# A change to a kernel

A Trainium2 kernel in raw Bass. Each change is traced through the code before it is run; then its result is given, and at the end why.

## The inputs

The reference program's inputs, by name, type and shape:

~~~text
x: float32 [256, 512]
src: int32 [4096]
dst: int32 [4096]
edge_weight: float32 [4096]
L0_gnn_weight: float32 [512, 512]
L0_gnn_bias: float32 [512]
L0_mix_Wq: float32 [512, 512]
L0_mix_bq: float32 [512]
L0_mix_Wk: float32 [512, 512]
L0_mix_bk: float32 [512]
L0_mix_Wv: float32 [512, 512]
L0_mix_bv: float32 [512]
L0_mix_Wp: float32 [512, 512]
L0_mix_bp: float32 [512]
L0_ffn_r_w1: float32 [512, 128]
L0_ffn_r_b1: float32 [128]
L0_ffn_r_w2: float32 [128, 3]
L0_ffn_r_b2: float32 [3]
L0_ffn_wq0: float32 [512, 512]
L0_ffn_wk0: float32 [512, 512]
L0_ffn_wv0: float32 [512, 512]
L0_ffn_wo0: float32 [512, 512]
L0_ffn_wq1: float32 [512, 512]
L0_ffn_wk1: float32 [512, 256]
L0_ffn_wv1: float32 [512, 256]
L0_ffn_wo1: float32 [512, 512]
L0_ffn_wq2: float32 [512, 512]
L0_ffn_wk2: float32 [512, 64]
L0_ffn_wv2: float32 [512, 64]
L0_ffn_wo2: float32 [512, 512]
L1_gnn_Wm: float32 [512, 256]
L1_gnn_bm: float32 [256]
L1_gnn_W1: float32 [512, 128]
L1_gnn_b1: float32 [128]
L1_gnn_gamma: float32 [128]
L1_gnn_beta: float32 [128]
L1_gnn_W2: float32 [128, 512]
L1_gnn_b2: float32 [512]
L1_mix_Wq: float32 [512, 512]
L1_mix_Wk: float32 [512, 512]
L1_mix_Wv: float32 [512, 512]
L1_mix_Wo: float32 [512, 512]
L1_mix_omega_q: float32 [64, 64]
L1_mix_omega_k: float32 [64, 64]
L1_ffn_router_w1: float32 [128, 512]
L1_ffn_router_b1: float32 [128]
L1_ffn_router_w2: float32 [8, 128]
L1_ffn_router_b2: float32 [8]
L1_ffn_norm_s_w: float32 [512]
L1_ffn_norm_s_b: float32 [512]
L1_ffn_norm_t_w: float32 [512]
L1_ffn_norm_t_b: float32 [512]
L1_ffn_sp_in_w: float32 [4, 1536, 512]
L1_ffn_sp_in_b: float32 [4, 1536]
L1_ffn_sp_out_w: float32 [4, 512, 512]
L1_ffn_sp_out_b: float32 [4, 512]
L1_ffn_tq_w: float32 [4, 512, 512]
L1_ffn_tq_b: float32 [4, 512]
L1_ffn_tk_w: float32 [4, 512, 512]
L1_ffn_tk_b: float32 [4, 512]
L1_ffn_tv_w: float32 [4, 512, 512]
L1_ffn_tv_b: float32 [4, 512]
L1_ffn_tp_w: float32 [4, 512, 512]
L1_ffn_tp_b: float32 [4, 512]
L1_ffn_cross_in_w: float32 [1536, 512]
L1_ffn_cross_in_b: float32 [1536]
L1_ffn_cross_out_w: float32 [512, 512]
L1_ffn_cross_out_b: float32 [512]
L1_ffn_norm_mlp_w: float32 [512]
L1_ffn_norm_mlp_b: float32 [512]
L1_ffn_mlp_w1: float32 [2048, 512]
L1_ffn_mlp_b1: float32 [2048]
L1_ffn_mlp_w2: float32 [512, 2048]
L1_ffn_mlp_b2: float32 [512]
~~~

## The kernel

This version passes the check below. Parts that the changes do not touch are left out, as marked.

~~~python
from contextlib import ExitStack
import numpy as np
import concourse.bass as bass
from concourse import mybir
ALU = mybir.AluOpType
ACT = mybir.ActivationFunctionType
AX = mybir.AxisListType
F32 = mybir.dt.float32
BF16 = mybir.dt.bfloat16
I32 = mybir.dt.int32
F32R = mybir.dt.float32r
P = 128
N = 256
D = 512
H = 8
NT = N // P
DC = D // P
HP = H // 2
# ... lines 19 to 21 left out
EG = 4
GROUPS = EC // EG
DEFERRED = 5
PLAIN_ORDER = [6, 7, 5]
# ... lines 26 to 28 left out
K0, K1 = 3, 4
SMALLEST = 2.0 ** -120
EPS = 1e-5
SCALE = 0.125
MASKED = -1e30
RAW = 19
# ... lines 35 to 100 left out
CANDIDATES, FETCHED = {"ffn_q": K0, "sp_q": K1}, DC
# ... lines 102 to 111 left out
            holds += [len(first) - 1] * wide
            n += wide
    return first, width, holds
RING_AT, RING_WIDTH, RING_HOLDS = ring()
def loads_until(n):
    return sum(RING_HOLDS[m] is not None for m in range(n % RAW, n + 1, RAW))
# ... lines 118 to 123 stand in the diff
LN_IN0, LN_FFN, LN_IN1, LN_GRAPH, LN_X3, LN_Z, LN_MLP = range(7)
def build(nc, x, edges, gate, cols, rows, router_rows, routers, omegas, weights, ffn_w, sp_w, tm_w,
          sp_cols, tm_cols, sp_row, tm_row, out):
    with ExitStack() as ctx:
        def sb(name, shape, dt=F32):
            return ctx.enter_context(nc.sbuf_tensor(name, shape, dt))
        def sem(name):
            return ctx.enter_context(nc.semaphore(name))
        wraw = sb("wraw", [P, RAW, D])
        wh = sb("wh", [P, SPLIT, DC, D], F32R)
        wl = sb("wl", [P, SPLIT, DC, D], F32R)
        rslot = sb("rslot", [P, ROWS, D])
        X = sb("X", [P, NT, D])
        XN = sb("XN", [P, NT, D])
        ZN = sb("ZN", [P, NT, D])
        XT = [sb(f"XT{i}", [P, DC, N], F32R) for i in range(2)]
        with ExitStack() as counting:
            hot_odd = counting.enter_context(nc.sbuf_tensor("hot_odd", [P, EG, 4, N], F32R))
        with ExitStack() as counting:
            hot5 = counting.enter_context(nc.sbuf_tensor("hot5", [P, EG, 4, N], BF16))
# ... lines 144 to 148 left out
        V = sb("V", [P, NT, HP, P + 1])
# ... lines 150 to 177 left out
        dst16 = sb("dst16", [P, 2, EG, N], BF16)
        edge_f = sb("edge_f", [P, 2, EC])
        ew = sb("ew", [P, 4, EC])
        ew16 = sb("ew16", [P, 2, EC], BF16)
        ewr = sb("ewr", [P, 2, EC], F32R)
        gmax = sb("gmax", [P, 4])
# ... lines 184 to 190 stand in the diff
        rowsum = sb("rowsum", [P, NT])
        rsum = sb("rsum", [P, NT])
# ... lines 193 to 199 stand in the diff
        hid_c = sb("hid_c", [P, 1])
        r = sb("r", [1, 64])
        ridx = sb("ridx", [1, 4], I32)
        hotlo5 = big2[:, 512:1024].bitcast(BF16).rearrange("p (c n) -> p c n", c=EG)
        hot6, hot7 = [b[:, :, :].rearrange("p a n -> p (a n)").bitcast(BF16).rearrange("p (c k n) -> p c k n", c=EG, k=4)
                      for b in (PR, PT)]
        hotlo6, hotlo7 = [b[:, :, :].rearrange("p t n -> p (t n)").bitcast(BF16).rearrange("p (c n) -> p c n", c=EG)
                          for b in (attT, att)]
        cnt, adj = XN[:, 0, :].rearrange("p (t n) -> p t n", t=NT), XN[:, 1, :].rearrange("p (t n) -> p t n", t=NT)
        hg = ZN
# ... lines 210 to 228 left out
        raw_loaded = [sem(f"raw_loaded{i}") for i in range(RAW)]
        high_done = sem("high_done")
        low_done = [sem("low_by_pool"), sem("low_by_vector")]
        high_taken = sem("high_taken")
        full_form = sem("full_form")
        split_high = sem("split_high")
        split_low = sem("split_low")
        q_high, q_low, k_high = sem("q_high"), sem("q_low"), sem("k_high")
        row_loaded = [sem(f"row_loaded{i}") for i in range(ROWS)]
        full = [sem(f"bank_full{i}") for i in range(ROTATING)]
        read = [sem(f"bank_read{i}") for i in range(ROTATING)]
        acc_full, acc_read = sem("acc_full"), sem("acc_read")
        x_loaded = [sem(f"x_loaded{t}") for t in range(NT)]
        edges_loaded, params_loaded = sem("edges_loaded"), sem("params_loaded")
        scol_loaded, tcol_loaded = sem("scol_loaded"), sem("tcol_loaded")
        consts = sem("consts")
        gate_max, gate_neg, gate_exp = sem("gate_max"), sem("gate_neg"), sem("gate_exp")
        hots_src, hots_src_by_vector = sem("hots_src"), sem("hots_src_by_vector")
        hots_dst, hots_weighted = sem("hots_dst"), sem("hots_weighted")
        weight_parts = sem("weight_parts")
        hots_plain, hots_scaled = sem("hots_plain"), sem("hots_scaled")
        hots_used, sums_full = sem("hots_used"), sem("sums_full")
# ... lines 251 to 257 stand in the diff
        phi_in, phi_exp, phi_ready = sem("phi_in"), sem("phi_exp"), sem("phi_ready")
        score_max, sums_inverted = sem("score_max"), sem("sums_inverted")
        heads_high = sem("heads_high")
        heads_low = [sem("heads_low_by_vector"), sem("heads_low_by_pool")]
        logit_max, logit_exp, route_ready = sem("logit_max"), sem("logit_exp"), sem("route_ready")
        out_ready, out_stored = sem("out_ready"), sem("out_stored")
        dve_step = sem("dve_step")
        def bank(job):
            return banks[TURN[job][1]]
        def filled(eng, job):
            eng.wait_ge(full[TURN[job][1]], TURN[job][0] + 1)
        def stored(eng, job):
            eng.wait_ge(read[TURN[job][1]], TURN[job][0] + 1)
        def full_of(job):
            return full[TURN[job][1]]
# ... lines 273 to 276 left out
        def low_ready(eng, k):
            if k in LOW_ON_VECTOR:
                eng.wait_ge(low_done[1], LOW_ON_VECTOR.index(k) + 1)
            else:
                eng.wait_ge(low_done[0], LOW_ON_POOL.index(k) + 1)
        def raw(k, choice=None):
            at = RING_AT[k] % RAW
            if RING_WIDTH[k] == 1:
                return wraw[:, at, :]
            return wraw[:, bass.ds(choice + at, 1), :].rearrange("p a n -> p (a n)")
# ... lines 287 to 304 left out
        def column(name, i=0):
            return col[:, COLS[name][0] + i:COLS[name][0] + i + 1]
        def by_pair(ap):
            return ap.rearrange("p (h n) -> p h n", h=HP)
        def token(t):
            return slice(t * P, (t + 1) * P)
# ... lines 311 to 317 left out
        def spread(j):
            return big2[:, j * 512:(j + 1) * 512].rearrange("p (t n) -> p t n", t=NT)
        block = ctx.enter_context(nc.Block())
        @block.sync
        def _(sp):
            for t in range(NT):
                sp.dma_start(X[:, t, :], x[t * P:(t + 1) * P, :]).then_inc(x_loaded[t], 16)
# ... lines 325 to 359 left out
            for w in WEIGHTS:
# ... lines 361 to 380 left out
                if w == "mix_v":
                    sp.dma_start(col[:, :], cols).then_inc(params_loaded, 16)
                if w == "mix_p":
                    sp.dma_start(router_w[:, :, :], routers).then_inc(params_loaded, 16)
                    sp.dma_start(rrow[:, :], router_rows).then_inc(params_loaded, 16)
                    sp.wait_ge(consts, ALL_CONSTS)
                    for i in range(2):
                        for b in range(2):
                            sp.dma_start(omega[64 * b:64 * b + 64, i, 64 * b:64 * b + 64], omegas[i, :, :])\
                              .then_inc(params_loaded, 16)
            for t in range(NT):
                sp.wait_ge(out_ready, t + 1)
                sp.dma_start(out[t * P:(t + 1) * P, :], ZN[:, t, :]).then_inc(out_stored, 16)
            sp.wait_ge(out_stored, 16 * NT)
        @block.tensor
        def _(pe):
            mm, transpose = nc.tensor.matmul, nc.tensor.transpose
            def take(job):
                turn, b = TURN[job]
                if turn:
                    pe.wait_ge(read[b], turn)
                return banks[b]
            def keep_warm(n, ps=acc[0]):
                for _ in range(n):
                    mm(ps[:, 0:P], ident[:, :], ident[:, :], start=True, stop=True)
# ... lines 406 to 414 left out
            def with_low(ps, w, src, t):
                for c in range(DC):
                    last = mm(ps[:, :], src[1][:, c, token(t)], parts(quarter(w, c))[0], start=False, stop=c == DC - 1)
                last.then_inc(full_of(f"{w}.{t}"), 1)
# ... lines 419 to 434 left out
            def turn_tile(prefix, src, n, t):
                pe.wait_ge(ln_out, 2 * n + t + 1)
                ps = take(f"{prefix}.{t}")
                for c in range(DC):
                    last = transpose(ps[:, token(c)], src[:, t, token(c)], ident[:, :])
                last.then_inc(full_of(f"{prefix}.{t}"), 1)
            def to_features(prefix, src, n):
                for t in range(NT):
                    turn_tile(prefix, src, n, t)
# ... lines 444 to 452 left out
            def both_tiles(w, src):
                pss = [take(f"{w}.{t}") for t in range(NT)]
                for c in range(DC + LAG):
# ... lines 456 to 466 left out
                    for t in range(NT):
                        mm(pss[t][:, :], src[0][:, b, token(t)], low, start=False, stop=False)
                        last = mm(pss[t][:, :], src[1][:, b, token(t)], high, start=False, stop=b == DC - 1)
                        if b == DC - 1:
                            last.then_inc(full_of(f"{w}.{t}"), 1)
            def routed_halves(w, src, high, low):
                pss = [take(f"{w}.{j}") for j in range(2)]
                def passes(c, w_part, x_part, begin=False, end=False):
                    for j in range(2):
# ... lines 476 to 479 left out
                        if end:
                            last.then_inc(full_of(f"{w}.{j}"), 1)
# ... lines 482 to 509 left out
            def per_feature(w, src, j, job=None, heads=None):
# ... lines 511 to 516 left out
                features_with_low(ps, w, src, j, range(DC)).then_inc(full_of(job or f"{w}.{j % 2}"), 1)
            def fresh_features(w, jobs, src, high, low):
# ... lines 519 to 528 left out
                for j in range(2):
                    features_with_low(pss[j], w, src, j, (2, 3)).then_inc(full_of(jobs[j]), 1)
            def turn_chunks(prefix, pss, src, n, t):
                pe.wait_ge(ln_out, 2 * n + t + 1)
                for j in range(2):
                    for f in range(2):
                        at = f * N + t * P
                        last = transpose(pss[j][:, at:at + P], src[:, t, token(2 * j + f)], ident[:, :])
                    if t == NT - 1:
                        last.then_inc(full_of(f"{prefix}.{j}"), 1)
# ... lines 539 to 545 left out
            def edge_group(g):
                if g in SOURCES_BY_VECTOR:
                    pe.wait_ge(hots_src_by_vector, SOURCES_BY_VECTOR.index(g) + 1)
                else:
                    pe.wait_ge(hots_src, EG * (g + 1))
                pe.wait_ge(hots_weighted, g + 1)
                h, _ = hots(g)
                for c in range(EG):
                    for t in range(NT):
                        last = mm(acc[t][:, :], h[:, c, 0, token(t)], h[:, c, 2:4, :], start=g == c == 0, stop=False,
                                  skip_group_check=True)
                last.then_inc(hots_used, 1)
            def late_counts():
                ps = take("cnt.late")
                for g in PLAIN_ORDER:
                    pe.wait_ge(hots_plain, PLAIN_ORDER.index(g) + 1)
                    h, _ = hots(g)
                    for c in range(EG):
                        for t in range(NT):
                            last = mm(ps[:, t * N:(t + 1) * N], h[:, c, 0, token(t)], h[:, c, 1, :],
# ... lines 566 to 576 stand in the diff
                if end:
                    last.then_inc(sums_full, 1)
            def linear_sums(name, kphi, first):
                pe.wait_ge(phi_ready, first + 2)
                for i in range(2):
                    ps = take(f"{name}.kv.{i}")
                    for p in range(2):
                        for t in range(NT):
                            last = mm(ps[:, p * (P + 1):(p + 1) * (P + 1)], kphi[:, t, token(2 * i + p)],
                                      V[:, t, 2 * i + p, :], start=t == 0, stop=t == NT - 1)
                    last.then_inc(full_of(f"{name}.kv.{i}"), 1)
            def linear_products(name, qphi, first):
# ... lines 589 to 591 left out
                for n in range(2 * NT):
                    t, i = divmod(n, 2)
                    ps = take(f"{name}.num.{n}")
# ... lines 595 to 598 left out
                    last.then_inc(full_of(f"{name}.num.{n}"), 1)
            def turn_heads(name, t):
# ... lines 601 to 605 left out
                last.then_inc(full_of(f"{name}.oT.{t}"), 1)
# ... lines 607 to 609 left out
            def router_hidden(n):
                pe.wait_ge(params_loaded, 16 * 7)
                if n == 0:
                    pe.wait_ge(pool_read, 3)
                else:
                    stored(pe, "r1.sum")
                ps = take(f"r{n}.hid")
                for c in range(DC):
                    last = mm(ps[:, 0:1], router_w[:, n, token(c)], pool_c[:, c:c + 1], start=c == 0, stop=c == DC - 1)
                last.then_inc(full_of(f"r{n}.hid"), 1)
            def router_logits(n):
                stored(pe, f"r{n}.hid")
                ps = take(f"r{n}.out")
                a, b = COLS[f"r{n}_w2"]
                mm(ps[0:1, 0:b - a], hid_c[:, :], col[:, a:b], start=True, stop=True)\
                    .then_inc(full_of(f"r{n}.out"), 1)
            def attention(name, behind_scores):
                a, causal = ATTENTIONS.index(name), name == "tm"
                def scores(pair):
# ... lines 629 to 639 left out
                    if not causal:
                        for t in range(NT):
                            at, last_tile = slice(t * N, (t + 1) * N), t == NT - 1
                            for q, k in ((0, 0), (0, 1), (1, 0)):
                                for i in range(2):
                                    last = mm(pss[i][:, at], halves_of(QR[q], token(t))[i],
                                              halves_of(KR[k], slice(None))[i], start=t == q == k == 0, stop=q == 1,
                                              skip_group_check=True)
                                    if last_tile and q == 1:
                                        last.then_inc(full_of(f"{name}.s{pair[i]}"), 1)
# ... lines 650 to 654 left out
                    for i in range(2):
# ... lines 656 to 658 left out
                        last.then_inc(full_of(f"{name}.s{pair[i]}"), 1)
                def turn_probs(h):
# ... lines 661 to 664 left out
                    last.then_inc(full_of(f"{name}.t{h}"), 1)
                def values(p):
# ... lines 667 to 671 left out
                    at = p % 2 * N
# ... lines 673 to 681 left out
                def spread_sums(j):
                    pe.wait_ge(sums_inverted, 2 * a + j + 1)
                    ps = take(f"{name}.r{j}")
                    for p in (2 * j, 2 * j + 1):
                        for t in range(NT):
                            at = p % 2 * N + t * P
                            last = transpose(ps[:, at:at + P], spread(j)[:, t, token(p % 2)], ident[:, :])
                    last.then_inc(full_of(f"{name}.r{j}"), 1)
# ... lines 690 to 713 left out
            transpose(take("gateT")[:, 0:P], gmax[:, 0:1].broadcast_to([P, P]), ident[:, :])\
                .then_inc(full_of("gateT"), 1)
# ... lines 716 to 743 left out
            def turn_table(job, table):
                ps = take(job)
                for t in range(NT):
                    for u in range(NT):
                        last = transpose(ps[:, u * N + t * P:u * N + (t + 1) * P], table[:, t, token(u)], ident[:, :])
                last.then_inc(full_of(job), 1)
            high_out(pe, "mix.oT.0")
            projected_0 = take("mix_p.0")
            with_high(projected_0, "mix_p", OT, 0)
# ... lines 753 to 755 left out
            with_low(projected_0, "mix_p", OT, 0)
            per_token("mix_p", OT, 1, "mix.oT")
            pe.wait_ge(adj_ready, 1)
            for u in range(NT):
                stored(pe, f"gnn.{u}")
            for t in range(NT):
                ps = take(f"adj.{t}")
                for u in range(NT):
# ... lines 764 to 774 stand in the diff
                    stored(pe, f"xT1.{t}")
            routed_halves("ffn_q", XT, lambda i: None, turned_whole)
            for j in range(2):
                per_feature("ffn_k", XT, j)
            per_token("ffn_v", XT, 0)
# ... lines 780 to 785 left out
            keep_warm(3)
            turn_tile("xT2", XN, LN_IN1, 0)
            keep_warm(3)
            ps = take("g.feat")
            for t in range(NT):
                high_out(pe, f"xT2.{t}")
                for c in range(DC):
                    for i, part in enumerate(graph_w(c * N, N)):
                        mm(ps[:, t * N:(t + 1) * N], XT[0][:, c, token(t)], part, start=t == c == i == 0, stop=False,
                           skip_group_check=True)
# ... lines 796 to 804 left out
            last.then_inc(full_of("g.feat"), 1)
# ... lines 806 to 809 left out
            for i, table in enumerate((attT, att)):
# ... lines 811 to 815 left out
                last.then_inc(full_of(f"g.msg.{i}"), 1)
# ... lines 817 to 824 left out
            last.then_inc(full_of("g.hid"), 1)
            for j in range(2):
                per_feature("per_q", XT, j)
            pe.wait_ge(ln_out, 2 * LN_GRAPH + 2)
# ... lines 829 to 831 left out
            last.then_inc(full_of("g.zT"), 1)
            for j in range(2):
                stored(pe, f"per_k.{j}")
            for job, lhs in (("kf", K), ("kn", ksq)):
                for t in range(NT):
# ... lines 837 to 843 left out
                    last.then_inc(full_of(f"per.{job}.{t}"), 1)
            for j in range(2):
                stored(pe, f"per_q.{j}")
            for job, rhs in (("qf", Q), ("qn", qsq)):
                for j in range(2):
# ... lines 849 to 852 left out
                    last.then_inc(full_of(f"per.{job}.{j}"), 1)
# ... lines 854 to 858 left out
            for t in range(NT):
                ps = take(f"g.out.{t}")
                three(ps[:, :], of(zT, slice(None), token(t)), graph_w(DC * (N + HID), D), True, False)
                mm(ps[:, :], ones, bias_parts[0], start=False, stop=False)
                mm(ps[:, :], ones, bias_parts[1], start=False, stop=True).then_inc(full_of(f"g.out.{t}"), 1)
            linear_products("per", qphi_p, 4)
            pss = []
            for t in range(NT):
                pe.wait_ge(x_graph, t + 1)
                pss.append(take(f"per_o.{t}"))
                mm(pss[t][:, :], ident[:, :], X[:, t, :], start=True, stop=False)
                turn_heads("per", t)
            for t in range(NT):
                high_out(pe, f"per.oT.{t}")
# ... lines 873 to 893 stand in the diff
                per_feature("sp_k", XT, j)
            per_token("sp_v", XT, 0)
            attention("sp", lambda: per_token("sp_v", XT, 1))
            per_feature("tm_k", XT2, 1)
            per_token("tm_v", XT2, 0)
# ... lines 899 to 908 left out
            keep_warm(8)
            two_chunks("xT4", ZN, LN_MLP)
            keep_warm(3)
# ... lines 912 to 915 left out
            for t in range(NT):
# ... lines 917 to 924 left out
                last.then_inc(full_of(f"down.{t}"), 1)
        @block.vector
        def _(dve):
            v = nc.vector
            steps = [0]
            def link(ins):
                steps[0] += 1
                ins.then_inc(dve_step, 1)
                dve.wait_ge(dve_step, steps[0])
# ... lines 934 to 937 left out
            def ln_stats(n, t, src, width=D):
                link(v.bn_stats(bn[:, t, :], src[:, t, 0:width]))
                link(v.bn_aggr(mv[:, t, :], bn[:, t, :]))
                v.tensor_scalar(ve[:, t:t + 1], mv[:, t, 1:2], EPS, None, ALU.add).then_inc(ln_var, 1)
            def ln_apply(n, t, src, dst, width=D):
                dve.wait_ge(ln_rstd, 2 * n + t + 1)
                v.tensor_scalar(dst[:, t, 0:width], src[:, t, 0:width], mv[:, t, 0:1], rstd[:, t:t + 1],
                                ALU.subtract, ALU.mult).then_inc(ln_out, 1)
            def equal(out, kind, g):
                counted = bank("iota")[:, 0:N].unsqueeze(1).broadcast_to([P, EG, N])
                ends = edge_f[:, kind, g * EG:(g + 1) * EG].unsqueeze(2).broadcast_to([P, EG, N])
                return v.tensor_tensor(out, counted, ends, ALU.is_equal)
            def source_hots(g):
                hots_free(dve, g)
                equal(hots(g)[0][:, :, 0, :], 0, g).then_inc(hots_src_by_vector, 1)
                if g == SOURCES_BY_VECTOR[-1]:
                    dve.wait_ge(hots_src_by_vector, len(SOURCES_BY_VECTOR))
                    dve.wait_ge(hots_dst, DEFERRED)
                    v.tensor_copy(gmax[:, 3:4], gmax[:, 2:3]).then_inc(read_of("iota"), 1)
# ... lines 957 to 960 left out
            def plain_hots(g):
                hots_free(dve, g)
                h, _ = hots(g)
                for c in range(EG):
                    for kind in range(2):
# ... lines 966 to 982 stand in the diff
                v.tensor_tensor(pair[1][:, :, token(t)], bank(job)[:, :].rearrange("p (c n) -> p c n", c=DC),
                                pair[0][:, :, token(t)].bitcast(F32), ALU.subtract).then_inc(read_of(job), 1)
            def chunks(ap, j):
                return ap[:, 2 * j:2 * j + 2, :]
            def by_chunk(job):
                return bank(job)[:, :].rearrange("p (c n) -> p c n", c=2)
            def value_row(t, name):
                job = f"{name}.{t}"
                filled(dve, job)
                v.tensor_tensor(V[:, t, :, 0:P], by_pair(bank(job)[:, :]), by_pair(row_there(name)), ALU.add)\
# ... lines 993 to 1002 left out
            def diagonals(name):
                for i in range(2):
                    job = f"{name}.kv.{i}"
                    filled(dve, job)
                    pairs, sums = slice(2 * i, 2 * i + 2), bank(job)[:, 0:2 * (P + 1)].rearrange("p (h n) -> p h n", h=2)
# ... lines 1008 to 1014 left out
            def linear_out(name, t):
                for n in (2 * t, 2 * t + 1):
# ... lines 1017 to 1019 left out
                    sums = bank(job)[:, 0:2 * (P + 2)].rearrange("p (k n) -> p k n", k=2)
                    inverse = den[:, t, 4 * i:4 * i + 4].rearrange("p (k b) -> p k b", k=2)
                    link(v.reciprocal(inverse, sums[:, :, P:P + 2]))
                    v.tensor_tensor(O[:, t, i * N:(i + 1) * N].rearrange("p (k b d) -> p k b d", k=2, b=2),
                                    sums[:, :, 0:P].rearrange("p k (b d) -> p k b d", b=2),
                                    inverse.unsqueeze(3).broadcast_to([P, 2, 2, 64]), ALU.mult).then_inc(read_of(job), 1)
# ... lines 1026 to 1029 left out
            def pooled():
                v.tensor_tensor(pool_c[:, :], pool_t[:, 0, :], pool_t[:, 1, :], ALU.add).then_inc(pool_read, 1)
            def route(n, k, groups, behind_max=lambda: None):
                w = k * groups
                a, b = (0, K0) if n == 0 else (K0, K0 + 2 * K1)
                lg, pr, hit, at = r[:, 0:w], r[:, 8:8 + w], r[:, 16:16 + w], r[:, 24:24 + groups]
# ... lines 1036 to 1039 left out
                v.tensor_reduce(r[:, 32:33], lg, AX.X, ALU.max, negate=True).then_inc(logit_max, 1)
# ... lines 1041 to 1043 left out
                link(v.tensor_scalar(lg, pr, r[:, 33:34], None, ALU.mult))
                link(v.tensor_reduce(r[:, 26:26 + groups], grouped(lg), AX.X, ALU.max))
                for i in range(groups):
                    last = v.scalar_tensor_tensor(hit[:, i * k:(i + 1) * k], lg[:, i * k:(i + 1) * k],
                                                  r[:, 26 + i:27 + i], desc[:, 4 - k:4], ALU.is_ge, ALU.mult)
                link(last)
                link(v.tensor_reduce(at, grouped(hit), AX.X, ALU.max))
                v.tensor_scalar(ridx[:, 2 * n:2 * n + groups], at, 1.0, -1.0, ALU.max, ALU.add).then_inc(route_ready, 1)
            def spatial_low():
                for j in range(2):
                    job = f"sp_o.{j}"
                    dve.wait_ge(split_high, 5 + j)
                    for f in range(2):
                        c = 2 * j + f
                        last = v.scalar_tensor_tensor(SP[1][:, c, :], bank(job)[:, f * N:(f + 1) * N],
                                                      scol[:, 2 * DC + c:2 * DC + c + 1], SP[0][:, c, :].bitcast(F32),
                                                      ALU.add, ALU.subtract)
                    last.then_inc(read_of(job), 1)
            def attention(name, behind_scores, ahead_of_last=lambda: None, behind_probs=lambda: None):
                a, causal = ATTENTIONS.index(name), name == "tm"
# ... lines 1064 to 1072 stand in the diff
                        ps = bank(f"{name}.s{h}")
                        if causal:
                            v.tensor_reduce(nmax[:, h, 0:1], ps[:, 0:P], AX.X, ALU.max, negate=True)
                            v.tensor_reduce(nmax[:, h, 1:2], ps[:, N:2 * N], AX.X, ALU.max, negate=True)\
                                .then_inc(score_max, 1)
                        else:
                            v.tensor_reduce(nmax[:, h, :], ps[:, :].rearrange("p (t n) -> p t n", t=NT), AX.X, ALU.max,
# ... lines 1080 to 1086 left out
                    for h in pair_of(p - 1):
# ... lines 1088 to 1090 left out
                        if h == H - 2:
                            invert_sums(1)
                behind_probs()
                for j in range(2):
                    dve.wait_ge(acc_full, 2 * a + j + 1)
                    stored(dve, f"{name}.r{j}")
                    v.tensor_tensor(O[:, j, :], acc[j][:, :], O[:, j, :], ALU.mult).then_inc(acc_read, 1)
                if name in LOWS_BY_VECTOR:
                    for j in range(2):
                        dve.wait_ge(heads_high, 2 * a + j + 1)
                        v.scalar_tensor_tensor(by_pairs(OT[1], j), O[:, j, :], 1.0, by_pairs(OT[0], j).bitcast(F32),
                                               ALU.mult, ALU.subtract).then_inc(heads_low[0], 1)
            def add_to_x(job):
                t = int(job[-1])
                filled(dve, job)
                v.tensor_tensor(X[:, t, :], bank(job)[:, :], X[:, t, :], ALU.add).then_inc(read_of(job), 1)
# ... lines 1107 to 1136 left out
            v.tensor_reduce(gmax[:, 0:1], ew[:, 0, :], AX.X, ALU.max).then_inc(gate_max, 1)
# ... lines 1138 to 1143 left out
            v.tensor_reduce(gmax[:, 1:2], bank("gateT")[:, 0:P], AX.X, ALU.max).then_inc(read_of("gateT"), 1)
            stored(dve, "gateT")
            v.tensor_scalar(gmax[:, 2:3], gmax[:, 1:2], 0.0, -1.0, ALU.max, ALU.mult).then_inc(gate_neg, 1)
# ... lines 1147 to 1150 left out
            v.tensor_tensor(ewr[:, 1, :], ew[:, 1, :], ewr[:, 0, :].bitcast(F32), ALU.subtract).then_inc(weight_parts, 1)
# ... lines 1152 to 1173 left out
            source_hots(2)
# ... lines 1175 to 1177 left out
            for j in range(2):
                job = f"mix_q.{j}"
                filled(dve, job)
                for f in range(2):
                    last = v.tensor_scalar(PR[:, 2 + j, f * N:(f + 1) * N], bank(job)[:, f * N:(f + 1) * N],
                                           column("mix_bq", 2 * j + f), None, ALU.add)
                last.then_inc(read_of(job), 1)
                elu_in(2 + j, job)
            source_hots(3)
            target_hots(4)
# ... lines 1188 to 1196 stand in the diff
                linear_out("mix", t)
            filled(dve, "cnt.late")
            v.tensor_scalar(cnt.rearrange("p t n -> p (t n)"), bank("cnt.late")[:, :], 1.0, None, ALU.min)\
                .then_inc(read_of("cnt.late"), 1)
            stored(dve, "cnt.late")
# ... lines 1202 to 1212 left out
            for t in range(NT):
                last = v.tensor_tensor(adj[:, t, token(t)], adj[:, t, token(t)], ident[:, :], ALU.add)
            link(last)
            v.tensor_reduce(deg[:, :], adj[:, :, :], AX.X, ALU.add).then_inc(deg_ready, 1)
# ... lines 1217 to 1234 left out
            for t in range(NT):
                pool_tile(f"xT1.{t}").then_inc(pool_read, 1)
            dve.wait_ge(pool_read, NT)
            pooled()
            dve.wait_ge(params_loaded, 16 * 7)
# ... lines 1240 to 1254 left out
            for j in range(2):
                job = f"ffn_q.{j}"
                dve.wait_ge(q_high, j + 1)
                v.scalar_tensor_tensor(chunks(QR[1], j), by_chunk(job), SCALE, chunks(QR[0], j).bitcast(F32), ALU.mult,
                                       ALU.subtract).then_inc(read_of(job), 1)
# ... lines 1260 to 1264 left out
            def ffn_values():
                filled(dve, "ffn_v.1")
                v.tensor_copy(V[:, 1, :, 0:P], by_pair(bank("ffn_v.1")[:, :])).then_inc(read_of("ffn_v.1"), 1)
# ... lines 1268 to 1277 left out
            v.tensor_tensor(mfeat, bank("g.feat")[:, :].rearrange("p (t n) -> p t n", t=NT),
                            brow[:, 0:N].unsqueeze(1).broadcast_to([P, NT, N]), ALU.add).then_inc(read_of("g.feat"), 1)
# ... lines 1280 to 1285 left out
            v.tensor_copy(V[:, 1, :, 0:P], by_pair(bank("per_v.1")[:, :])).then_inc(read_of("per_v.1"), 1)
# ... lines 1287 to 1309 left out
            def exp_out(u, dst):
                dve.wait_ge(phi_exp, 4 + u + 1)
                if u < 2:
                    ins = v.scalar_tensor_tensor(by_head(dst), PT[:, u, 0:H].unsqueeze(2).broadcast_to([P, H, 64]), 1e-8,
                                                 by_head(PR[:, u, :]), ALU.max, ALU.mult)
                else:
                    ins = v.scalar_tensor_tensor(dst, PT[:, u, :], 1e-8, PR[:, u, :], ALU.max, ALU.mult)
# ... lines 1317 to 1326 left out
            def add_graph(t):
                stored(dve, f"g.out.{t}")
                v.tensor_tensor(X[:, t, :], X[:, t, :], graph_out[:, t, :], ALU.add).then_inc(x_graph, 1)
            add_graph(0)
            linear_out("per", 0)
            add_graph(1)
# ... lines 1333 to 1350 stand in the diff
            dve.wait_ge(full_form, 2)
# ... lines 1352 to 1357 stand in the diff
            dve.wait_ge(scol_loaded, 16)
            v.tensor_scalar(scol[:, DC:2 * DC], scol[:, DC:2 * DC], SCALE, None, ALU.mult).then_inc(key_bias, 1)
            dve.wait_ge(key_bias, 1)
            for j in range(2):
                job = f"sp_q.{j}"
                dve.wait_ge(q_high, 2 * SPLIT_SCORES.index("sp") + j + 1)
                for f in range(2):
                    c = 2 * j + f
                    last = v.scalar_tensor_tensor(QR[1][:, c, :], bank(job)[:, f * N:(f + 1) * N], scol[:, c:c + 1],
                                                  QR[0][:, c, :].bitcast(F32), ALU.add, ALU.subtract)
# ... lines 1368 to 1400 left out
            for t in range(NT):
                job = f"cr_o.{t}"
                filled(dve, job)
                v.tensor_tensor(XN[:, t, :], bank(job)[:, :], XN[:, t, :], ALU.add).then_inc(read_of(job), 1)
# ... lines 1405 to 1423 left out
            for t in range(NT):
                job = f"down.{t}"
                filled(dve, job)
                v.tensor_tensor(ZN[:, t, :], bank(job)[:, :], X[:, t, :], ALU.add).then_inc(out_ready, 1)
        @block.scalar
        def _(act):
            s = nc.scalar
            def round_quarter(k, choice=None):
# ... lines 1432 to 1437 left out
                s.activation(parts(k)[0], raw(k, choice), ACT.Copy, scale=scale).then_inc(high_done, 1)
# ... lines 1439 to 1452 left out
            def scaled_hots(g):
                act.wait_ge(hots_plain, PLAIN_ORDER.index(g) + 1)
# ... lines 1455 to 1476 left out
            def attention(name, *meanwhile):
                a, causal = ATTENTIONS.index(name), name == "tm"
                quarters = [quarter(w, c) for w in meanwhile for c in range(DC)]
                for h in range(H):
                    act.wait_ge(score_max, H * a + h + 1)
# ... lines 1482 to 1536 left out
            s.copy(bank("iota")[:, 0:N], iota16[:, :]).then_inc(full_of("iota"), 1)
# ... lines 1538 to 1577 left out
            for j in range(2):
                filled(act, f"ffn_q.{j}")
                s.activation(QR[0][:, 2 * j:2 * j + 2, :].rearrange("p c n -> p (c n)"), bank(f"ffn_q.{j}")[:, :], ACT.Copy,
                             scale=SCALE).then_inc(q_high, 1)
# ... lines 1582 to 1593 left out
            take_whole("per_v.0", V[:, 0, :, 0:P], by_pair)
# ... lines 1595 to 1600 left out
            weight_high("per_o")
            for j in range(2):
                scaled(f"per_q.{j}", Q, j, qsq)
            for u, job in enumerate(both("per.kn", "per.qn")):
                performer_exp(u, job)
            act.wait_ge(att_ready, 1)
            for t in range(NT):
                job = f"g.out.{t}"
# ... lines 1609 to 1616 stand in the diff
            filled(act, "r1.hid")
            s.activation(hid_c[:, :], bank("r1.hid")[:, 0:1], ACT.Gelu, bias=column("r1_b1"),
                         scale=1.0 / N).then_inc(read_of("r1.hid"), 1)
            act.wait_ge(logit_max, 2)
            s.activation(r[:, 8:8 + 2 * K1], r[:, 0:2 * K1], ACT.Exp, bias=r[:, 32:33], accum_out=r[:, 34:35])\
                .then_inc(logit_exp, 1)
            for j in range(2):
# ... lines 1624 to 1626 left out
                shifted(f"xT3.{j}", XT[0], lambda c: column("ns_b", c), j, lambda c: column("ns_w", c))\
                    .then_inc(split_high, 1)
            act.wait_ge(route_ready, 2)
            weight_high("sp_q", choice=s.value_load(ridx[0:1, 2:3], min_val=0, max_val=K1 - 1))
# ... lines 1631 to 1664 left out
            for j in range(FC // 2):
# ... lines 1666 to 1669 left out
                for f in range(2):
                    last = s.activation(gf[j % 4][:, f, :], bank(job)[:, f * N:(f + 1) * N], ACT.Gelu,
                                        bias=column("up_b", 2 * j + f))
# ... lines 1673 to 1676 left out
        def _(pool):
# ... lines 1678 to 1681 left out
                ins.then_inc(consts, 1)
                pool.wait_ge(consts, made[0])
            def diagonal(tile):
                make(g.memset(tile[:, :], 0.0))
                make(g.affine_select(out=tile[:, :], in_=tile[:, :], compare_op=ALU.not_equal, fill=1.0, base=0,
# ... lines 1687 to 1694 stand in the diff
                    k = quarter(w, c)
                    if k in LOW_ON_POOL:
                        pool.wait_ge(high_done, k + 1)
                        hi, lo = parts(k)
                        g.tensor_tensor(lo, raw(k, choice), hi.bitcast(F32), ALU.subtract).then_inc(low_done[0], 1)
                        low_ready(pool, k)
            def heads_lows(name):
                for j in range(2):
                    pool.wait_ge(heads_high, 2 * ATTENTIONS.index(name) + j + 1)
                    g.tensor_tensor(by_pairs(OT[1], j), O[:, j, :], by_pairs(OT[0], j).bitcast(F32), ALU.subtract)\
                        .then_inc(heads_low[1], 1)
            def source_hots(n, cs=range(EG)):
                hots_free(pool, n)
                for c in cs:
                    e = n * EG + c
                    g.tensor_scalar(hots(n)[0][:, c, 0, :], iota16[:, :], edge_f[:, 0, e:e + 1], None, ALU.is_equal)\
                        .then_inc(hots_src, 1)
                    pool.wait_ge(hots_src, e + 1)
# ... lines 1713 to 1718 left out
            source_hots(0, range(1))
            rsqrt(LN_IN0)
            pool.wait_ge(ln_out, 2 * LN_IN0 + 2)
            weight_low("mix_v")
            weight_low("mix_k")
            source_hots(0, range(1, EG))
            weight_low("mix_q")
            weight_low("gnn")
# ... lines 1727 to 1731 left out
            make(g.memset(V[:, :, :, P:P + 1], 1.0))
            make(g.memset(halves[:, :], 0.0))
            for b in range(2):
                s = slice(64 * b, 64 * b + 64)
                make(g.memset(halves[s, s], 1.0))
# ... lines 1737 to 1750 stand in the diff
            rsqrt(LN_FFN)
            pool.wait_ge(route_ready, 1)
            weight_low("ffn_q", g.value_load(ridx[0:1, 0:1], min_val=0, max_val=K0 - 1))
            pool.wait_ge(low_done[1], LOW_ON_VECTOR.index(quarter("ffn_k", DC - 1)) + 1)
            for w in ("ffn_v", "ffn_o", "per_v", "graph"):
                weight_low(w)
            rsqrt(LN_IN1)
            for w in ("per_k", "per_q", "per_o"):
                weight_low(w)
# ... lines 1760 to 1763 left out
            g.tensor_scalar(ones, ident[0:1, :], 0.0, 1.0, ALU.mult, ALU.add).then_inc(graph_bias, 1)
            g.tensor_copy(bias_parts[0], row("graph_out")[0:1, :]).then_inc(graph_bias, 1)
            pool.wait_ge(graph_bias, 2)
            g.tensor_tensor(bias_parts[1], row("graph_out")[0:1, :], bias_parts[0].bitcast(F32), ALU.subtract)\
                .then_inc(graph_bias, 1)
            rsqrt(LN_X3)
# ... lines 1770 to 1772 left out
            pool.wait_ge(low_done[1], LOW_ON_VECTOR.index(quarter("sp_k", DC - 1)) + 1)
# ... lines 1774 to 1782 left out
            pool.wait_ge(ln_out, 2 * LN_MLP + 2)
# ... lines 1784 to 1851 left out
~~~

## The check

Each version is built for the chip and then run in the instruction-level simulator with its race detector on. The run must end, and the outputs must be finite and agree with the reference within bounds. A version can fail by a data race, a semaphore race, a deadlock, NaN or inf, wrong values, a read of memory that it has not written, or a refusal by the build. The simulator fills memory that was never written with NaN and refuses most reads of bytes that still belong to an earlier tile. The race detector takes semaphore waits and drains, with what follows from them, as order. Queue order serves between TensorE's matmuls and transposes, except in the row-tile case below; on another engine it does not order a compute instruction's write after an earlier compute instruction's read, whatever the distance. It also counts as data races, when nothing orders them, two engines on one PSUM bank and 32-partition quadrant, reads included; two matmuls from different row tiles of one tiling mode into one bank and quadrant; and two Pool instructions in which different Q7 cores both read or both write the same 16 partitions, the cores being counted from each operand's start partition. A wait on an engine's compute instruction covers its earlier compute instructions. Most reads of SBUF or PSUM bytes last written under another tensor's name are refused, padding included.

## Change 1, to the kernel above

~~~diff
--- before.py
+++ after.py
@@ -118,6 +118,7 @@
 def held_last(n):
     return next((RING_HOLDS[m] for m in range(n - RAW, -1, -RAW) if RING_HOLDS[m] is not None), None)
 LOW_ON_VECTOR = [4 * WEIGHTS.index(w) + c for w, cs in (("mix_v", (1, 3)), ("mix_k", (3,)), ("mix_q", (1, 3)), ("ffn_k", range(DC)),
+                                                        ("sp_q", (3,)),
                                                         ("sp_k", range(DC))) for c in cs]
 LOW_ON_POOL = [k for k in range(4 * len(WEIGHTS)) if k not in LOW_ON_VECTOR]
 HIGH = both("xT0", "mix.oT", "xT1", "xT2", "g.msg", "per.oT")
@@ -184,7 +185,7 @@
         bn = sb("bn", [P, NT, 6])
         mv = sb("mv", [P, NT, 2])
         ve = sb("ve", [P, NT])
-        rstd = sb("rstd", [P, NT])
+        rstd = sb("rstd", [P, 2 * NT])
         half = sb("half", [P, NT])
         deg = sb("deg", [P, NT])
         dinv = sb("dinv", [P, NT])
@@ -193,7 +194,6 @@
         valid = sb("valid", [P, NT])
         nmax = sb("nmax", [P, H, NT])
         psum_ = sb("psum_", [P, H, NT])
-        rprob = sb("rprob", [P, NT, H])
         den = sb("den", [P, NT, H])
         pool_t = sb("pool_t", [P, NT, DC])
         pool_c = sb("pool_c", [P, DC])
@@ -251,7 +251,7 @@
         dst_ready, late_sums, pool_read = sem("dst_ready"), sem("late_sums"), sem("pool_read")
         ln_var, ln_rstd, ln_out = sem("ln_var"), sem("ln_rstd"), sem("ln_out")
         key_bias = sem("key_bias")
-        x_graph = sem("x_graph")
+        x_graph, mean_scaled = sem("x_graph"), sem("mean_scaled")
         biases_added, graph_bias = sem("biases_added"), sem("graph_bias")
         deg_ready, dinv_ready = sem("deg_ready"), sem("dinv_ready")
         adj_ready, att_ready = sem("adj_ready"), sem("att_ready")
@@ -566,11 +566,11 @@
                                       start=g == PLAIN_ORDER[0] and c == t == 0,
                                       stop=g == PLAIN_ORDER[-1] and c == EG - 1, skip_group_check=True)
                 last.then_inc(full_of("cnt.late"), 1)
-            def edge_sums(g, cs):
+            def edge_sums(g, cs, ts=range(NT)):
                 pe.wait_ge(hots_scaled, SCALED_ORDER.index(g) + 1)
                 h, hlo = hots(g)
                 for c in cs:
-                    for t in range(NT):
+                    for t in ts:
                         src, end = h[:, c, 0, token(t)], g == SCALED_ORDER[-1] and c == EG - 1
                         for part in (h[:, c, 2, :], h[:, c, 3, :], hlo[:, c, :]):
                             last = mm(acc[t][:, N:], src, part, start=False, stop=False, skip_group_check=True)
@@ -764,11 +764,16 @@
                     last = mm(ps[:, :], adj[:, u, token(t)], hg[:, u, :], start=u == 0, stop=u == NT - 1)
                 last.then_inc(full_of(f"adj.{t}"), 1)
             edge_sums(6, range(EG))
-            to_features("xT1", XN, LN_FFN)
-            edge_sums(7, range(1))
+            turn_tile("xT1", XN, LN_FFN, 0)
+            edge_sums(7, range(1), range(1))
+            turn_tile("xT1", XN, LN_FFN, 1)
+            edge_sums(7, range(1), range(1, NT))
+            edge_sums(7, range(1, 2))
             router_hidden(0)
+            edge_sums(7, range(2, 3), range(1))
             router_logits(0)
-            edge_sums(7, range(1, EG))
+            edge_sums(7, range(2, 3), range(1, NT))
+            edge_sums(7, range(3, EG))
             edge_sums(5, range(EG))
             def turned_whole(i):
                 for t in range(NT):
@@ -873,21 +878,25 @@
                 with_high(pss[t], "per_o", OT, t, begin=False)
                 stored(pe, f"per.oT.{t}")
                 with_low(pss[t], "per_o", OT, t)
+            sums = take("r1.sum")
+            def pool_tokens(t):
+                stored(pe, f"per_o.{t}")
+                pe.wait_ge(mean_scaled, t + 1)
+                for c in range(DC):
+                    mm(sums[:, c:c + 1], X[:, t, token(c)], rstd[:, t:t + 1], start=t == c == 0, stop=False,
+                       skip_group_check=True)
+                return mm(sums[:, 0:DC], V[:, 0, 0, P:P + 1].broadcast_to([P, P]),
+                          pool_t[:, t, 0:1].broadcast_to([P, DC]), start=False, stop=t == NT - 1, skip_group_check=True)
+            pool_tokens(0)
             keep_warm(8)
-            sums = take("r1.sum")
-            for t in range(NT):
-                pe.wait_ge(ln_out, 2 * LN_X3 + t + 1)
-                for c in range(DC):
-                    last = mm(sums[:, c:c + 1], XN[:, t, token(c)], V[:, 0, 0, P:P + 1], start=t == c == 0,
-                              stop=t == NT - 1, skip_group_check=True)
-                if t == 0:
-                    keep_warm(2)
-            last.then_inc(full_of("r1.sum"), 1)
+            pool_tokens(1).then_inc(full_of("r1.sum"), 1)
+            keep_warm(3)
+            router_hidden(1)
+            pe.wait_ge(ln_out, 2 * LN_X3 + NT)
             turned = [take(f"xT3.{j}") for j in range(2)]
             turn_chunks("xT3", turned, ZN, LN_Z, 0)
-            router_hidden(1)
+            router_logits(1)
             turn_chunks("xT3", turned, ZN, LN_Z, 1)
-            router_logits(1)
             keep_warm(8)
             routed_halves("sp_q", XT, lambda i: pe.wait_ge(split_high, 1 + i), lambda i: pe.wait_ge(split_low, 2 + i))
             for j in range(2):
@@ -966,17 +975,17 @@
                         last = v.tensor_scalar(h[:, c, kind, :], iota16[:, :], edge_f[:, kind, g * EG + c:g * EG + c + 1],
                                                None, ALU.is_equal)
                 last.then_inc(hots_plain, 1)
-            def weight_low(w):
+            def weight_low(w, choice=None):
                 for c in range(DC):
                     k = quarter(w, c)
                     if k in LOW_ON_VECTOR:
                         dve.wait_ge(high_done, k + 1)
                         hi, lo = parts(k)
                         if w == "sp_k":
-                            v.scalar_tensor_tensor(lo, raw(k), SCALE, hi.bitcast(F32), ALU.mult, ALU.subtract)\
+                            v.scalar_tensor_tensor(lo, raw(k, choice), SCALE, hi.bitcast(F32), ALU.mult, ALU.subtract)\
                                 .then_inc(low_done[1], 1)
                         else:
-                            v.tensor_tensor(lo, raw(k), hi.bitcast(F32), ALU.subtract).then_inc(low_done[1], 1)
+                            v.tensor_tensor(lo, raw(k, choice), hi.bitcast(F32), ALU.subtract).then_inc(low_done[1], 1)
             def turned_low(prefix, pair, t):
                 job = f"{prefix}.{t}"
                 high_out(dve, job)
@@ -1064,9 +1073,9 @@
                 def invert_sums(j):
                     hs = slice(4 * j, 4 * j + 4)
                     stored(dve, f"{name}.s{4 * j + 3}")
-                    link(v.reciprocal(rprob[:, :, hs].rearrange("p t h -> p h t"), psum_[:, hs, :]))
-                    v.tensor_copy(spread(j).rearrange("p t (h n) -> p t h n", n=64),
-                                  rprob[:, :, hs].unsqueeze(3).broadcast_to([P, NT, 4, 64])).then_inc(sums_inverted, 1)
+                    v.reciprocal(spread(j).rearrange("p t (h n) -> p t h n", n=64),
+                                 psum_[:, hs, :].rearrange("p h t -> p t h").unsqueeze(3).broadcast_to([P, NT, 4, 64]))\
+                        .then_inc(sums_inverted, 1)
                 for p in range(HP + 1):
                     for h in pair_of(p):
                         filled(dve, f"{name}.s{h}")
@@ -1188,9 +1197,9 @@
             for j in range(2):
                 elu_out(2 + j, qphi_m[:, 2 * j:2 * j + 2, :].rearrange("p c n -> p (c n)"))
             plain_hots(6)
-            source_hots(4)
             dve.wait_ge(consts, ALL_CONSTS)
             diagonals("mix")
+            source_hots(4)
             for g in PLAIN_ORDER[1:]:
                 plain_hots(g)
             for t in range(NT):
@@ -1333,18 +1342,30 @@
             linear_out("per", 1)
             for t in range(NT):
                 turned_low("per.oT", OT, t)
-            for t in range(NT):
-                filled(dve, f"per_o.{t}")
-                ln_stats(LN_X3, t, bank(f"per_o.{t}")[:, :].unsqueeze(1).broadcast_to([P, NT, D]))
+            def sums_of(t):
+                return bank(f"per_o.{t}")[:, :].unsqueeze(1).broadcast_to([P, NT, D])
+            def pooled_mean(t):
+                dve.wait_ge(ln_rstd, 2 * LN_X3 + t + 1)
+                v.scalar_tensor_tensor(pool_t[:, t, 0:1], mv[:, t, 0:1], -1.0, rstd[:, t:t + 1], ALU.mult, ALU.mult)\
+                    .then_inc(mean_scaled, 1)
             def normed_variance(t):
                 link(v.tensor_scalar(ve[:, t:t + 1], mv[:, t, 1:2], rstd[:, t:t + 1], rstd[:, t:t + 1], ALU.mult, ALU.mult))
                 v.tensor_scalar(ve[:, t:t + 1], ve[:, t:t + 1], EPS, None, ALU.add).then_inc(ln_var, 1)
-            for t in range(NT):
-                ln_apply(LN_X3, t, bank(f"per_o.{t}")[:, :].unsqueeze(1).broadcast_to([P, NT, D]), XN)
-                normed_variance(t)
+            filled(dve, "per_o.0")
+            ln_stats(LN_X3, 0, sums_of(0))
+            pooled_mean(0)
+            stored(dve, "per_o.0")
+            ln_apply(LN_X3, 0, X, XN)
+            filled(dve, "per_o.1")
+            ln_stats(LN_X3, 1, sums_of(1))
+            normed_variance(0)
+            pooled_mean(1)
+            stored(dve, "per_o.1")
+            ln_apply(LN_X3, 1, X, XN)
+            normed_variance(1)
             for t in range(NT):
                 dve.wait_ge(ln_rstd, 2 * LN_Z + t + 1)
-                v.tensor_scalar(ZN[:, t, :], XN[:, t, :], rstd[:, t:t + 1], None, ALU.mult).then_inc(ln_out, 1)
+                v.tensor_scalar(ZN[:, t, :], XN[:, t, :], rstd[:, NT + t:NT + t + 1], None, ALU.mult).then_inc(ln_out, 1)
             route(1, K1, 2, lambda: scale_shift("xT3.1", xsf, 1, "ns_w", "ns_b").then_inc(full_form, 1))
             dve.wait_ge(split_high, 1)
             scale_shift("xT3.0", xsf, 0, "ns_w", "ns_b").then_inc(full_form, 1)
@@ -1352,6 +1373,7 @@
             for j in range(2):
                 low_of(XT, chunks(xsf, j), j, 1 + j).then_inc(split_low, 1)
                 scale_shift(f"xT3.{j}", xtf, j, "nt_w", "nt_b").then_inc(read_of(f"xT3.{j}"), 1)
+            weight_low("sp_q", v.value_load(ridx[0:1, 2:3], min_val=0, max_val=K1 - 1))
             weight_low("sp_k")
             for j in range(2):
                 low_of(XT2, chunks(xtf, j), j, 3 + j).then_inc(split_low, 1)
@@ -1609,8 +1631,10 @@
                 filled(act, job)
                 s.activation(graph_out[:, t, :], bank(job)[:, :], ACT.Relu, scale=valid[:, t:t + 1]).then_inc(read_of(job), 1)
             turned_high("per.oT", OT)
-            for t in range(NT):
-                act.wait_ge(ln_out, 2 * LN_X3 + t + 1)
+            act.wait_ge(params_loaded, 16 * 7)
+            s.activation(hid_c[:, :], column("r1_b1"), ACT.Gelu)
+            for t in range(NT):
+                act.wait_ge(ln_var, 2 * LN_X3 + t + 1)
                 s.copy(X[:, t, :], bank(f"per_o.{t}")[:, :]).then_inc(read_of(f"per_o.{t}"), 1)
             filled(act, "r1.sum")
             s.copy(pool_c[:, :], bank("r1.sum")[:, 0:DC]).then_inc(read_of("r1.sum"), 1)
@@ -1687,8 +1711,9 @@
                                      pattern=[[-1, P]], channel_multiplier=1))
             def rsqrt(n):
                 for t in range(NT):
+                    at = NT * (n == LN_Z) + t
                     pool.wait_ge(ln_var, 2 * n + t + 1)
-                    g.tensor_tensor(rstd[:, t:t + 1], ve[:, t:t + 1], half[:, 0:1], ALU.pow).then_inc(ln_rstd, 1)
+                    g.tensor_tensor(rstd[:, at:at + 1], ve[:, t:t + 1], half[:, 0:1], ALU.pow).then_inc(ln_rstd, 1)
                     pool.wait_ge(ln_rstd, 2 * n + t + 1)
             def weight_low(w, choice=None):
                 for c in range(DC):
@@ -1737,14 +1762,14 @@
             make(g.memset(KV[:, :, :], 0.0))
             make(g.memset(omega[:, :, :], 0.0))
             assert made[0] == ALL_CONSTS
+            weight_low("mix_p")
+            pool.wait_ge(hots_plain, len(PLAIN_ORDER))
             for i, name in enumerate(("gnn", "mix_p")):
                 slot = BIAS_ROWS.index(name)
                 pool.wait_ge(row_loaded[slot % ROWS], 16 * (slot // ROWS + 1))
                 for t in range(NT):
                     g.tensor_tensor(X[:, t, :], X[:, t, :], row(name), ALU.add).then_inc(biases_added, 1)
                     pool.wait_ge(biases_added, NT * i + t + 1)
-            pool.wait_ge(hots_plain, 1)
-            weight_low("mix_p")
             pool.wait_ge(deg_ready, 1)
             g.tensor_tensor(dinv[:, :], deg[:, :], half[:, :], ALU.pow).then_inc(dinv_ready, 1)
             pool.wait_ge(dinv_ready, 1)
~~~

### Trace

1. Hunks in order.
- `LOW_ON_VECTOR` gains sp_q quarter 3, between ffn_k and sp_k.
- `rstd` widens to 4 columns; `rprob` is dropped; semaphore `mean_scaled` is added.
- `edge_sums` takes `ts`; the group 7 sums are spread around the xT1 transposes and router 0.
- r1.sum is now formed from `X`, `rstd`, `pool_t` and the ones column; the r1.hid, xT3 and r1.out order changes.
- Vector `weight_low` takes a choice; `invert_sums` is one reciprocal; `source_hots(4)` moves behind `diagonals("mix")`.
- The LN_X3 sequence is interleaved; Vector lowers sp_q.
- Scalar gets an early Gelu into `hid_c`, and its copies wait on `ln_var`.
- Pool `rsqrt` uses columns 2 and 3 for LN_Z; mix_p lows precede the bias adds, behind which stands a wait for `hots_plain` 3.

2. Do the `LOW_ON_VECTOR` counts match issue order? Vector calls `weight_low("sp_q", ...)` directly before `weight_low("sp_k")`, as in the list. Before them stand mix_v 2, mix_k 1, mix_q 2 and ffn_k 4, so sp_q.3 raises `low_done[1]` to 10 and sp_k to 11..14. Pool's wait through `LOW_ON_VECTOR.index(quarter("sp_k", DC - 1)) + 1` becomes 14. `low_ready` and `LOW_ON_POOL` are computed from the same list, so Pool's smaller count follows.

3. Is `ridx` safe for Vector's `value_load`? `route(1)` writes it on Vector with `route_ready`, and no direct wait follows. The next scale_shift raises `full_form` to 2 and `dve.wait_ge(full_form, 2)` stands before the load. That increment comes from an instruction behind the ridx write, so the wait covers it. The raw candidate is read after `dve.wait_ge(high_done, k + 1)`, that is after Scalar has read the same slice. `raw(k, choice)` gives [P, 512], as `parts(k)` does. Scalar's sp_q highs need `route_ready` 2 and the split_high work, both before this point, so no cycle arises here.

4. `rstd` and `ve` in LN_X3. LN_X3 = 4: `ln_stats(0)` raises `ln_var` to 9, `ln_stats(1)` to 10, `normed_variance(0)` to 11 and `normed_variance(1)` to 12. Pool takes them in the order 9, 10, 11, 12. `normed_variance(0)` overwrites ve[0]; `pooled_mean(0)` has waited `ln_rstd` 9, hence Pool's read is over. For t=1 the wait is 10. LN_Z results go to columns 2 and 3, and the ZN line reads `rstd[:, NT + t:NT + t + 1]`. Thus PE can still be reading columns 0 and 1 while Pool writes. No value is lost.

5. Do Scalar and Vector meet on a per_o bank? Scalar waits `ln_var` 9 for t=0; this increment follows the linked bn_stats, the only Vector read of that bank now. `ln_apply(LN_X3, 0, X, XN)` reads SBUF, after `stored(dve, "per_o.0")`. Vector's next PSUM read is per_o.1, and Scalar touches that bank only at `ln_var` 10. PE's read of the old X for the residual ended before per_o was full, on which Vector's statistics waited. Scalar's write is ordered.

6. r1.sum. `pool_tokens(0)` waits for the X copy and for `mean_scaled` 1, which is behind Vector's wait on `ln_rstd` 9, so PE is ordered after Pool's rstd write too. For t=0, c=0 start clears the bank's bits and writes column 0. Columns 1..3 find clear bits and overwrite; the Trainium skill's PSUM page states this rule. Then the ones matmul adds -mean·rstd to all four columns. For t=1 everything accumulates and the last matmul carries the increment. The sum is (x-mean)·rstd over 256 tokens, the former value. All operands are fp32: [P,P] stationary with step 0, [P,4] moving. `keep_warm` writes acc[0], another bank. `V[..., P]` is memset by Pool as a constant and value rows write 0:P only.
`pool_t[:, t, 0:1]` was last read by Vector's `pooled`; many links lie between.

7. Router order. `router_hidden(1)` needs `stored r1.sum`, done by Scalar's copy. `router_logits(1)` needs r1.hid read by Scalar, whose Gelu waits only for r1.hid. Between them PE waits `ln_out` 10 and then 11, produced by Vector before `route(1)`. `TURN` is left out. r1.hid is taken before xT3, but bank waits point at older jobs already being drained; no printed line makes a cycle.

8. Early Gelu: `params_loaded` 16*7 is the full count of cols, routers, rows and four omegas. The r0 reader of `hid_c` on PE ended before later PE jobs that Scalar waited on. The real write is behind r1.hid, which PE computes after Scalar's r1.sum copy, issued after the early Gelu. The write after write is covered.

9. `invert_sums` lost its link. Does Vector's write to `spread(j)` lose an order? `stored(dve, s{4j+3})` waits for Scalar, which waited on that head's `score_max`; this covers Vector's instructions up to there. PE's earlier reads of `spread` ended before `stored r{j}` of the previous attention. Shapes: out [P,2,4,64]; in is psum_ [P,4,2] turned to [P,2,4] and broadcast. Three free dims, and the value is 1/sum as before.

10. Group 7: t0 c0; t1 c0; c1 both; c2 t0; c2 t1; c3 both. All eight pairs occur once. The new order makes PE wait for `hots_scaled` of group 7 before transposing xT1.1. If Scalar turned xT1 before scaling group 7 this would lock. Scalar's lines 1538-1577 are left out, so no finding can rest on them.

11. `source_hots(4)` behind `diagonals("mix")`: Vector now waits for mix.kv before group 4's sources. Should PE run `edge_group(4)` before `linear_sums`, that locks; PE lines 716-743 are left out. The iota bank is released later, and whether mix.kv needs that bank also depends on unseen `TURN`.

12. Pool: mix_p lows need the highs only. Then `hots_plain` 3 is reached by Vector through plain_hots 6, 7 and 5; the printed lines before it need no `biases_added`. SP's row waits are left out. `weight_low("mix_p")` no longer waits for plain 6, but touches only weight buffers.

13. Weighing: every printed dependency closes. The riskiest new access is PE's read of X and rstd in `pool_tokens`, closed by `stored(pe, f"per_o.{t}")` with `pe.wait_ge(mean_scaled, t + 1)`. What remains is a deadlock in the moved group 4 or group 7 work, which only unseen lines could cause. The forecast is a pass.

Verdict before the run: it passes the check (chance of passing: 78 in 100).

### Result

The version passed the check. It also gave the right result on a Trainium2 chip.

## Why change 1 passed

A near version failed with a data race:

~~~text
PsumBankConflict: PSUM bank conflict (core 0): Activation READ(bank3) and the earlier DVE READ(bank3) both use PSUM bank 3, partitions 0-31, and nothing orders them: the earlier instruction is DVE instruction #228 and engine Activation is only synchronized with DVE instructions through #226.
Prior Instruction I-3843 : DVE BNStats wait:S[bank_full3]>=15 out=[dt.float32@bn_set:[[12, 128], [1, 6]]] in=[dt.float32@bank3_set:[[512, 128], [1, 512]]]  update:S[dve_step]++1
Current Instruction I-4629 : ACT TensorCopy wait:S[bank_full3]>=15 out=[dt.float32@X_set:[[1024, 128], [1, 512]]] in=[dt.float32@bank3_set:[[512, 128], [1, 512]]]  update:S[bank_read3]++1
~~~

From that version to this one:

~~~diff
--- before.py
+++ after.py
@@ -1635,5 +1635,5 @@
             s.activation(hid_c[:, :], column("r1_b1"), ACT.Gelu)
             for t in range(NT):
-                filled(act, f"per_o.{t}")
+                act.wait_ge(ln_var, 2 * LN_X3 + t + 1)
                 s.copy(X[:, t, :], bank(f"per_o.{t}")[:, :]).then_inc(read_of(f"per_o.{t}"), 1)
             filled(act, "r1.sum")
~~~

The weakest place is the shared bank of `per_o.{t}`. Vector reads it in `ln_stats(LN_X3, t, sums_of(t))`, and Scalar copies the same bank into `X`.

`act.wait_ge(ln_var, 2 * LN_X3 + t + 1)` keeps them apart. With `LN_X3` = 4 it waits for 9, then 10. Those increments come from the `ve` instruction at the end of `ln_stats`. It stands behind the linked `bn_stats`, so the bank read has finished. Vector does not return to the bank: it waits `stored(dve, "per_o.0")` and applies the norm from `X`.

The near version had `filled(act, f"per_o.{t}")` there. Its message shows `DVE BNStats` and `ACT TensorCopy` both starting on `S[bank_full3]>=15`, both reading bank 3, with Scalar ordered only through Vector instruction #226 and the read being #228. The message does not say which `t` it is.

The rule that two engines may not read one bank and quadrant unordered comes from the check and the message. The Trainium skill's PSUM page agrees: reads against reads collide on trn2, Scalar with Vector included. The near version on a chip: not run.

The trace in hindsight. The forecast was right. Step 5 decided it: it asked about exactly this bank and closed it with `ln_var` 9 and 10, both of which recount correctly.

Step 1 is false in one place: "the bias adds, behind which stands a wait for `hots_plain` 3". The wait stands between `weight_low("mix_p")` and the bias adds, as step 12 has it.

Step 13 ranked the `pool_tokens` reads as riskiest, while the near version broke at step 5's bank.

Steps 7, 10, 11 and 12 rested in part on left-out lines (`TURN`, Scalar's order before group 7, PE's place for `edge_group(4)`, SP's row waits). The pass settles that none of these deadlocks in this version.

To carry over. When a second engine is moved to read a PSUM bank and quadrant that another engine also reads, check that one of the two is ordered behind the other's read, for example by a wait on an increment of that read or of a later compute instruction of the same engine, since both waiting on the bank's full semaphore orders neither.
